# A change to a kernel

A Trainium2 kernel in Tile for eight cores. Each change is traced through the code before it is run; then its result is given, and at the end why.

## The inputs

From the reference program:

~~~python
kernel_name = 'mk_decoder_postln_d1_seqx_r8_c1697f'
~~~

The reference program's inputs, by name, type and shape, before any split over the cores:

~~~text
x: bfloat16 [8, 128, 128]
ctx_1024: bfloat16 [8, 128, 128]
mask_BxS2_ff0: bfloat16 [8, 128]
L0_attn_gate_w: bfloat16 [128, 1, 7]
L0_attn_gate_b: bfloat16 [128]
L0_attn_cand_w: bfloat16 [128, 1, 7]
L0_attn_cand_b: bfloat16 [128]
L0_attn_log_decay: bfloat16 [128]
L0_attn_out_w: bfloat16 [128, 128]
L0_attn_out_b: bfloat16 [128]
L0_attn_norm_w: bfloat16 [128]
L0_xattn_Wq: bfloat16 [128, 128]
L0_xattn_bq: bfloat16 [128]
L0_xattn_Wk: bfloat16 [128, 128]
L0_xattn_bk: bfloat16 [128]
L0_xattn_Wv: bfloat16 [128, 128]
L0_xattn_bv: bfloat16 [128]
L0_xattn_Wp: bfloat16 [128, 128]
L0_xattn_bp: bfloat16 [128]
L0_ffn_router_gate: bfloat16 [8, 128]
L0_ffn_w_gate: bfloat16 [8, 512, 128]
L0_ffn_router_up: bfloat16 [8, 128]
L0_ffn_w_up: bfloat16 [8, 512, 128]
L0_ffn_router_down: bfloat16 [8, 512]
L0_ffn_w_down: bfloat16 [8, 128, 512]
~~~

## The kernel

This version passes the check below.

~~~python
import math
import ml_dtypes
import numpy as np
from concourse import mybir
F32 = mybir.dt.float32
BF = mybir.dt.bfloat16
F16 = mybir.dt.float16
ALU = mybir.AluOpType
ACTF = mybir.ActivationFunctionType
AX = mybir.AxisListType
ET = mybir.EngineType
CAP = 3.3895e38
RMS_EPS = 1.1920929e-07
LN_EPS = 1e-05
C3 = ("core_a", "core_b", "hbm")
def input_shard_spec():
    return {
        "x": (C3, None, None),
        "ctx_1024": (C3, None, None),
        "mask_BxS2_ff0": (C3, None),
    }
def kernel(tc, ins, outs):
    nc = tc.nc
    out = outs[0]
    P = 128
    H = 16
    r = np.arange(P)
    d = r[None, :] - r[:, None]
    parts = [np.where(d > 0, -CAP, CAP), np.where(d < 0, -CAP, CAP), (r[:, None] // 8 == np.arange(H)[None, :])]
    cst = nc.inline_tensor(np.concatenate([np.asarray(a, np.float32) for a in parts], axis=1).astype(ml_dtypes.bfloat16), name="consts")
    cid = nc.inline_tensor(np.concatenate([np.eye(P), np.eye(P) - 1.0 / P], axis=1).astype(np.float32).astype(ml_dtypes.bfloat16), name="ident_c")
    with tc.sbuf_pool(name="c", bufs=1) as cp, tc.psum_pool(name="ps", bufs=8) as pp:
        def T(name, shape, dt=BF):
            return cp.tile(shape, dt, name=name)
        def PS(shape, dt=F32):
            return pp.tile(shape, dt, name="bank", tag="bank")
        xTp = T("xTp", [P, 160])
        xs_ = T("x_s", [P, P]); ctx = T("ctx", [P, P]); ow = T("ow", [P, P])
        con = T("con", [P, 2 * P + H]); idt = T("idt", [P, 2 * P])
        gw = T("gw", [P, 7]); cw = T("cw", [P, 7])
        gbr = T("gbr", [1, P]); cbr = T("cbr", [1, P])
        bvr = T("bvr", [1, P]); bpr = T("bpr", [1, P]); bqr = T("bqr", [1, P])
        ldec = T("ldec", [P, 1]); bk = T("bk", [P, 1]); obc = T("obc", [P, 1]); nwc = T("nwc", [P, 1]); bpl = T("bpl", [P, 1])
        wq = T("wq", [P, P]); wk = T("wk", [P, P]); wv = T("wv", [P, P]); wp = T("wp", [P, P])
        mcol = T("mcol", [P, 1]); mrow = T("mrow", [P, P])
        rgu = T("rgu", [16, P]); rdn = T("rdn", [8, 512])
        wg = [T("wg%d" % i, [P, 1024]) for i in range(4)]
        wu = [T("wu%d" % i, [P, 1024]) for i in range(4)]
        wd = [T("wd%d" % i, [P, 4, 512]) for i in range(2)]
        I = {k: v[tuple(slice(None) for _ in v.shape)] for k, v in ins.items()}
        row = lambda a: a.unsqueeze(0)
        col = lambda a: a.unsqueeze(1)
        sp, act, pool = nc.sync.dma_start, nc.scalar.dma_start, nc.gpsimd.dma_start
        ident = idt[:, 0:P]; cen = idt[:, P:2 * P]
        capq, capk = (con[:, P * i:P * i + P] for i in range(2))
        hm = con[:, 2 * P:2 * P + H]
        bI = lambda t, n: t.unsqueeze(1).to_broadcast([P, n, P])
        bW = lambda w, lo, n: w[:, lo:lo + n].unsqueeze(2).to_broadcast([P, n, P])
        SC = 1.0 / (8.0 ** 0.5)
        with tc.manual_schedule():
            sp(out=xs_[:], in_=I["x"][0])
            act(out=idt[:], in_=cid[:, :])
            nc.scalar.preload_act_table_set("exp_and_others")
            sp(out=gw[:], in_=I["L0_attn_gate_w"].rearrange("d o k -> d (o k)"))
            sp(out=cw[:], in_=I["L0_attn_cand_w"].rearrange("d o k -> d (o k)"))
            sp(out=ow[:], in_=I["L0_attn_out_w"])
            sp(out=nwc[:], in_=col(I["L0_attn_norm_w"]))
            sp(out=wq[:], in_=I["L0_xattn_Wq"])
            sp(out=obc[:], in_=col(I["L0_attn_out_b"]))
            sp(out=ctx[:], in_=I["ctx_1024"][0])
            sp(out=wk[:], in_=I["L0_xattn_Wk"])
            sp(out=wp[:], in_=I["L0_xattn_Wp"])
            sp(out=rgu[0:8, :], in_=I["L0_ffn_router_gate"])
            sp(out=rgu[8:16, :], in_=I["L0_ffn_router_up"])
            sp(out=bpl[:], in_=col(I["L0_xattn_bp"]))
            sp(out=bpr[:], in_=row(I["L0_xattn_bp"]))
            for i in range(4):
                nc.sync.dma_start_transpose(out=wg[i][:], in_=I["L0_ffn_w_gate"][2 * i:2 * i + 2].rearrange("e i h -> (e i) h"))
            for i in range(4):
                nc.sync.dma_start_transpose(out=wu[i][:], in_=I["L0_ffn_w_up"][2 * i:2 * i + 2].rearrange("e i h -> (e i) h"))
            for i in range(2):
                nc.sync.dma_start_transpose(out=wd[i][:], in_=I["L0_ffn_w_down"][4 * i:4 * i + 4].rearrange("e h i -> (e h) i"))
            pool(out=gbr[:], in_=row(I["L0_attn_gate_b"]))
            pool(out=cbr[:], in_=row(I["L0_attn_cand_b"]))
            pool(out=con[:], in_=cst[:, :])
            pool(out=ldec[:], in_=col(I["L0_attn_log_decay"]))
            pool(out=mrow[:], in_=I["mask_BxS2_ff0"].to_broadcast([P, P]))
            wz = T("wz", [P, 512])
            nc.vector.memset(wz[:], 0.0)
            nc.vector.memset(xTp[:, 0:16], 0.0)
            nc.vector.memset(xTp[:, 144:160], 0.0)
            ones = T("ones", [1, P]); halves = T("halves", [1, P])
            nhalf = T("nhalf", [P, 1], F32); epsq = T("epsq", [P, 1], F32)
            eps = T("eps", [P, 2], F32); ones32 = T("ones32", [1, P], F32); epc = T("epc", [1, 1], F32)
            nc.vector.memset(ones[:], 1.0)
            nc.vector.memset(halves[:], 0.5)
            nc.vector.memset(nhalf[:], -0.5)
            nc.vector.memset(epsq[:], LN_EPS)
            nc.vector.memset(eps[:, 0:1], RMS_EPS)
            nc.vector.memset(eps[:, 1:2], LN_EPS)
            nc.vector.memset(ones32[:], 1.0)
            nc.vector.memset(epc[:], math.sqrt(P * LN_EPS))
            vm = T("vm", [P, 17 * P])
            nc.vector.memset(vm[:], 0.0)
            onec = T("onec", [P, 2])
            nc.vector.memset(onec[:], 1.0)
            id16 = T("id16", [P, P], F16)
            def warm(n, w_=512):
                w = PS([P, 512])
                for _ in range(n):
                    nc.tensor.matmul(w[:, 0:w_], lhsT=wz[:, 0:P], rhs=wz[:, 0:w_], start=True, stop=True)
            S = [None] * 4; st = [None] * 4
            def qmask(j):
                S[j] = PS([P, 4, P])
                nc.tensor.matmul(S[j][:], lhsT=ident, rhs=bI(cmq[:], 4), start=True, stop=False)
            def kmask(j):
                st[j] = PS([P, 4, P])
                nc.tensor.matmul(st[j][:], lhsT=ident, rhs=bI(cmk[:], 4), start=True, stop=False)
            def rsqrt(dst, src, mul, eps_):
                t = T(dst.name + "_t", [P, 1], F32)
                nc.scalar.activation(t[:], src, ACTF.Ln, scale=mul, bias=eps_)
                return nc.scalar.activation(dst[:], t[:], ACTF.Exp, scale=-0.5)
            warm(5)
            xtp = PS([P, P], BF)
            nc.tensor.transpose(xtp[:], xs_[:], ident)
            gwh = T("gwh", [P, 7]); gwf = T("gwf", [P, 7], F32); cwf = T("cwf", [P, 7], F32); nwf = T("nwf", [P, 2], F32)
            dga = T("dga", [P, 4, P]); dgb = [T("dgb%d" % k, [P, P]) for k in range(3)]
            dca = T("dca", [P, 2, P]); dcb = T("dcb", [P, 4, P]); dcc = T("dcc", [P, P])
            xpT = T("xpT", [P, P], F16)
            owT = T("owT", [P, P]); ctxT = T("ctxT", [P, P]); own = T("own", [P, P], F16); inwc = T("inwc", [P, P], F16)
            xc = T("xc", [P, P], F32); xsq = T("xsq", [P, P], F32); ex2 = T("ex2", [P, 1], F32)
            wqc = T("wqc", [P, P], F16); wqn = T("wqn", [P, P], F16); owq = T("owq", [P, P], F16)
            bks = T("bks", [P, 1], F32); kT = T("kT", [P, P]); owTc = T("owTc", [P, P], F16)
            cmq = T("cmq", [P, P]); cmk = T("cmk", [P, P])
            tap = lambda k: xTp[:, 13 + k:13 + k + P]
            xT = xTp[:, 16:144]
            nc.vector.tensor_copy(xTp[:, 16:144], xtp[:])
            nc.vector.tensor_scalar(out=gwf[:], in0=gw[:], scalar1=0.5, scalar2=None, op0=ALU.mult)
            nc.vector.tensor_scalar(out=gwh[:], in0=gw[:], scalar1=0.5, scalar2=None, op0=ALU.mult)
            nc.vector.tensor_tensor(out=dga[:], in0=bI(ident, 4), in1=bW(gwh, 0, 4), op=ALU.mult)
            nc.vector.tensor_copy(cwf[:], cw[:])
            nc.vector.tensor_tensor(out=dca[:], in0=bI(ident, 2), in1=bW(cw, 4, 2), op=ALU.mult)
            nc.vector.tensor_copy(nwf[:, 0:1], nwc[:])
            nc.vector.tensor_copy(nwf[:, 1:2], obc[:])
            nc.vector.tensor_scalar(out=own[:], in0=ow[:], scalar1=nwf[:, 0:1], scalar2=0.5, op0=ALU.mult, op1=ALU.mult)
            nc.vector.tensor_scalar(out=xpT[:], in0=xtp[:], scalar1=nwf[:, 1:2], scalar2=None, op0=ALU.add)
            nc.vector.tensor_scalar(out=inwc[:], in0=cen, scalar1=nwf[:, 0:1], scalar2=None, op0=ALU.mult)
            nc.gpsimd.tensor_tensor(out=dcb[:], in0=bI(ident, 4), in1=bW(cw, 0, 4), op=ALU.mult)
            pool(out=mcol[:], in_=I["mask_BxS2_ff0"].rearrange("o s -> s o"))
            pool(out=bk[:], in_=col(I["L0_xattn_bk"]))
            pool(out=wv[:], in_=I["L0_xattn_Wv"])
            pool(out=bvr[:], in_=row(I["L0_xattn_bv"]))
            pool(out=bqr[:], in_=row(I["L0_xattn_bq"]))
            for k in range(3):
                nc.scalar.activation(dgb[k][:], ident, ACTF.Copy, scale=gwf[:, 4 + k:5 + k])
            nc.scalar.activation(dcc[:], ident, ACTF.Copy, scale=cwf[:, 6:7])
            conv = PS([P, 2, P]); xcp = PS([P, P]); trp = PS([P, P], BF); trc = PS([P, P], BF); wcp = PS([P, P]); ocp = PS([P, P])
            nc.tensor.matmul(conv[:, 0, :], lhsT=gbr[:], rhs=halves[:], start=True, stop=False)
            nc.tensor.matmul(conv[:, 1, :], lhsT=cbr[:], rhs=ones[:], start=False, stop=False)
            cv = lambda t, l, k, stop=False: nc.tensor.matmul(conv[:, t, :], lhsT=l, rhs=tap(k), start=False, stop=stop)
            nc.tensor.matmul(xcp[:], lhsT=xT, rhs=cen, start=True, stop=True)
            warm(1)
            cv(0, dgb[0][:], 4)
            nc.tensor.transpose(trp[:], ow[:], ident)
            cv(0, dgb[1][:], 5)
            for k in range(4):
                cv(0, dga[:, k, :], k)
            cv(0, dgb[2][:], 6)
            nc.tensor.matmul(wcp[:], lhsT=cen, rhs=wq[:], start=True, stop=True)
            for k in range(4):
                cv(1, dcb[:, k, :], k)
            for k in range(2):
                cv(1, dca[:, k, :], 4 + k)
            cv(1, dcc[:], 6, True)
            nc.tensor.transpose(trc[:], ctx[:], ident)
            nc.tensor.matmul(ocp[:], lhsT=own[:], rhs=cen, start=True, stop=True)
            decay = T("decay", [P, 1], F32)
            nc.scalar.activation(xsq[:], xcp[:], ACTF.Square, accum_out=ex2[:])
            nc.scalar.activation(owT[:], trp[:], ACTF.Copy, scale=0.5)
            nc.scalar.activation(decay[:], ldec[:], ACTF.Exp)
            nc.scalar.copy(xc[:], xcp[:])
            nc.scalar.copy(wqc[:], wcp[:])
            th = T("th", [P, 2, P], F32)
            nc.scalar.activation(th[:], conv[:], ACTF.Tanh)
            nc.scalar.preload_act_table_set("natural_log_exp_and_others")
            nc.vector.tensor_tensor(out=cmq[:], in0=capq, in1=mrow[:], op=ALU.min)
            nc.vector.tensor_copy(id16[:], ident)
            nc.vector.tensor_copy(ctxT[:], trc[:])
            kp = PS([P, P]); vp = PS([P, P])
            awx = PS([P, 2, P]); awp = awx[:, 0, :]; xwp = awx[:, 1, :]
            nc.tensor.matmul(awp, lhsT=own[:], rhs=wqc[:], start=True, stop=True)
            nc.tensor.matmul(xwp, lhsT=xT, rhs=wqc[:], start=True, stop=True)
            nc.tensor.matmul(kp[:], lhsT=wk[:], rhs=ctxT[:], start=True, stop=True)
            gated = T("gated", [P, P], F32)
            nc.vector.scalar_tensor_tensor(out=gated[:], in0=th[:, 0, :], scalar=1.0, in1=th[:, 1, :], op0=ALU.add, op1=ALU.mult)
            hT = T("hT", [P, P])
            nc.vector.tensor_tensor_scan(out=hT[:], data0=decay[:].to_broadcast([P, P]), data1=gated[:], initial=0.0, op0=ALU.mult, op1=ALU.add)
            nc.vector.tensor_copy(owTc[:], ocp[:])
            nc.vector.tensor_scalar(out=bks[:], in0=bk[:], scalar1=SC, scalar2=None, op0=ALU.mult)
            nc.vector.tensor_scalar(out=kT[:], in0=kp[:], scalar1=SC, scalar2=bks[:], op0=ALU.mult, op1=ALU.add)
            nc.vector.tensor_scalar(out=wqn[:], in0=wqc[:], scalar1=nwf[:, 0:1], scalar2=None, op0=ALU.mult)
            ya = PS([P, P]); yb = PS([P, P])
            nc.tensor.matmul(ya[:], lhsT=xpT[:], rhs=ident, start=True, stop=False)
            nc.tensor.matmul(yb[:], lhsT=xpT[:], rhs=inwc[:], start=True, stop=False)
            qmask(0)
            nc.tensor.matmul(ya[:], lhsT=hT[:], rhs=owT[:], start=False, stop=True)
            nc.tensor.matmul(yb[:], lhsT=hT[:], rhs=owTc[:], start=False, stop=True)
            rwp = PS([P, 16 + P], BF); rtp = rwp[:, 0:16]; wpTp = rwp[:, 16:16 + P]
            rT = T("rT", [P, 16]); wpT = T("wpT", [P, P], F32); rc = T("rc", [P, 16], F32); bp32 = T("bp32", [P, 1], F32)
            nc.tensor.transpose(rtp, rgu[:], ident[0:16, 0:16])
            nc.tensor.transpose(wpTp, wp[:], ident)
            qmask(1)
            sq = T("sq", [P, P], F32); ss = T("ss", [P, 1], F32); rr = T("rr", [P, 1], F32)
            nc.scalar.activation(sq[:], ya[:], ACTF.Square, accum_out=ss[:])
            rsqrt(rr, ss[:], 1.0 / P, eps[:, 0:1])
            xW = T("xW", [P, P], F16); ync = T("ync", [P, P], F32)
            scr = T("scr", [P, P], F32); scr2 = T("scr2", [P, P], F32)
            c2 = T("c2", [P, 1], F32); d2 = T("d2", [P, 1], F32)
            nc.vector.scalar_tensor_tensor(out=scr[:], in0=yb[:], scalar=2.0, in1=xc[:], op0=ALU.mult, op1=ALU.mult, accum_out=d2[:])
            nc.vector.tensor_copy(ync[:], yb[:])
            nc.vector.tensor_tensor(out=cmk[:], in0=capk, in1=mcol[:].to_broadcast([P, P]), op=ALU.min)
            nc.vector.scalar_tensor_tensor(out=scr2[:], in0=yb[:], scalar=1.0, in1=ync[:], op0=ALU.mult, op1=ALU.mult, accum_out=c2[:])
            nc.vector.tensor_copy(owq[:], awp)
            v1 = T("v1", [P, 2], F32); rs1 = T("rs1", [P, 1], F32)
            nc.vector.tensor_scalar(out=v1[:, 0:1], in0=c2[:], scalar1=rr[:], scalar2=d2[:], op0=ALU.mult, op1=ALU.add)
            nc.vector.tensor_scalar(out=v1[:, 1:2], in0=v1[:, 0:1], scalar1=rr[:], scalar2=ex2[:], op0=ALU.mult, op1=ALU.add)
            qw = T("qw", [P, P], F16)
            k16 = [T("k16_%d" % j, [P, 4, P]) for j in range(4)]
            for j in range(4):
                nc.gpsimd.tensor_tensor(out=k16[j][:], in0=bI(kT[:], 4), in1=bW(hm, 4 * j, 4), op=ALU.mult)
            pool(out=rdn[:], in_=I["L0_ffn_router_down"])
            nc.scalar.copy(rT[:], rtp)
            nc.scalar.copy(xW[:], xwp)
            nc.scalar.copy(wpT[:], wpTp)
            yrp = PS([P, P + 16]); ywp = yrp[:, 0:P]; rcp = yrp[:, P:P + 16]
            nc.tensor.matmul(ywp, lhsT=xpT[:], rhs=wqn[:], start=True, stop=False)
            nc.tensor.matmul(rcp, lhsT=cen, rhs=rT[:], start=False, stop=False)
            nc.tensor.matmul(ywp, lhsT=hT[:], rhs=owq[:], start=False, stop=True)
            kmask(0)
            qmask(2)
            kmask(1)
            nc.tensor.matmul(vp[:], lhsT=ctxT[:], rhs=wv[:], start=True, stop=False)
            nc.tensor.matmul(vp[:], lhsT=ones[:], rhs=bvr[:], start=False, stop=True)
            nc.scalar.copy(rc[:], rcp)
            nc.vector.scalar_tensor_tensor(out=qw[:], in0=ywp, scalar=rr[:], in1=xW[:], op0=ALU.mult, op1=ALU.add)
            rsqrt(rs1, v1[:, 1:2], 1.0 / P, eps[:, 1:2])
            nc.scalar.preload_act_table_set("exp_and_others")
            nc.scalar.copy(bp32[:], bpl[:])
            vdst = vm[:, 0:16 * 136].rearrange("p (h c) -> p h c", c=136)[:, :, 0:8]
            nc.vector.tensor_copy(vdst, vp[:].rearrange("p (h c) -> p h c", c=8))
            dr = T("dr", [P, P], F16)
            nc.vector.tensor_scalar(out=dr[:], in0=ident, scalar1=rs1[:], scalar2=None, op0=ALU.mult)
            kmask(2)
            qmask(3)
            nm = [T("nm%d" % j, [P, 4]) for j in range(4)]
            pT = [T("pT%d" % j, [P, 4, P]) for j in range(4)]
            qp = PS([P, P])
            nc.tensor.matmul(qp[:], lhsT=bqr[:], rhs=ones[:], start=True, stop=False)
            nc.tensor.matmul(qp[:], lhsT=qw[:], rhs=dr[:], start=False, stop=True)
            qT = T("qT", [P, P])
            wsum = T("wsum", [P, 1], F32); wpc = T("wpc", [P, P], F16); bsum = T("bsum", [1, 1], F32); bpc = T("bpc", [1, P], F16)
            nc.vector.tensor_copy(qT[:], qp[:])
            z1 = T("z1", [P, P], F32); x1 = T("x1", [P, P], F16)
            nc.vector.scalar_tensor_tensor(out=z1[:], in0=ync[:], scalar=rr[:], in1=xc[:], op0=ALU.mult, op1=ALU.add)
            def kq(j):
                for hh in range(4):
                    nc.tensor.matmul(st[j][:, hh, :], lhsT=k16[j][:, hh, :], rhs=qT[:], start=False, stop=False)
            def scores(j):
                nc.tensor.matmul(S[j][:], lhsT=qT[:], rhs=k16[j][:], start=False, stop=True)
            def expo(j):
                for hh in range(4):
                    nc.tensor.matmul(st[j][:, hh, :], lhsT=nm[j][:, hh:hh + 1].to_broadcast([P, P]), rhs=ident, start=False, stop=(hh == 3))
                nc.scalar.activation(pT[j][:], st[j][:], ACTF.Exp)
            rec = T("rec", [P, H], F32); rex = T("rex", [P, H, 8], F16)
            def totals(j):
                for hh in range(4):
                    t = sums[j // 3]; c = (4 * j + hh) % 12
                    nc.tensor.matmul(t[:, c:c + 1], lhsT=pT[j][:, hh, :], rhs=onec[:, 0:1], start=True, stop=True)
            def attend(j):
                for hh in range(4):
                    h = 4 * j + hh
                    nc.tensor.matmul(av[:], lhsT=vm[:, h * P:(h + 1) * P], rhs=pT[j][:, hh, :], start=(h == 0), stop=(h == 15))
            def recips(lo, n, t):
                nc.vector.reciprocal(rec[:, lo:lo + n], t[:])
                nc.vector.tensor_copy(rex[:, lo:lo + n, :], rec[:, lo:lo + n].unsqueeze(2).to_broadcast([P, n, 8]))
            scores(0)
            scores(1)
            kq(0)
            scores(2)
            scores(3)
            for j in range(4):
                nc.vector.tensor_reduce(out=nm[j][:], in_=S[j][:], axis=AX.X, op=ALU.max, negate=True)
            expo(0)
            kq(1)
            expo(1)
            kmask(3)
            kq(2)
            expo(2)
            kq(3)
            wrp = PS([P, 32]); wrh = T("wrh", [P, 16], F16); wrl = T("wrl", [P, 16], F16); bpR = T("bpR", [1, 16], F32)
            nc.tensor.matmul(wrp[:, 0:16], lhsT=wpT[:], rhs=rc[:], start=True, stop=True)
            nc.tensor.matmul(wrp[0:1, 16:32], lhsT=bp32[:], rhs=rc[:], start=True, stop=True)
            nc.vector.tensor_scalar(out=x1[:], in0=z1[:], scalar1=rs1[:], scalar2=None, op0=ALU.mult)
            nc.vector.tensor_copy(wrh[:], wrp[:, 0:16])
            nc.vector.tensor_copy(bpR[:], wrp[0:1, 16:32])
            nc.vector.tensor_tensor(out=wrl[:], in0=wrp[:, 0:16], in1=wrh[:], op=ALU.subtract)
            nc.vector.tensor_reduce(out=wsum[:], in_=wp[:], axis=AX.X, op=ALU.add)
            nc.vector.tensor_scalar(out=wsum[:], in0=wsum[:], scalar1=1.0 / P, scalar2=None, op0=ALU.mult)
            nc.vector.tensor_scalar(out=wpc[:], in0=wp[:], scalar1=wsum[:], scalar2=None, op0=ALU.subtract)
            nc.vector.tensor_reduce(out=bsum[:], in_=bpr[:], axis=AX.X, op=ALU.add)
            nc.vector.tensor_scalar(out=bsum[:], in0=bsum[:], scalar1=1.0 / P, scalar2=None, op0=ALU.mult)
            nc.vector.tensor_scalar(out=bpc[:], in0=bpr[:], scalar1=bsum[:], scalar2=None, op0=ALU.subtract)
            expo(3)
            av = PS([P, P]); sums = [PS([P, 12]), PS([P, 4])]
            totals(0)
            attend(0)
            totals(1)
            attend(1)
            x1Tp = PS([P, P], F16); x1T = T("x1T", [P, P], F16)
            nc.tensor.transpose(x1Tp[:], x1[:], id16[:])
            nc.scalar.copy(x1T[:], x1Tp[:])
            totals(2)
            attend(2)
            z2 = PS([P, P + 4]); z2t = PS([P, P]); lg = PS([P, 2, 8]); lgf = lg[:].rearrange("p r e -> p (r e)")
            nc.tensor.matmul(z2[:, 0:P], lhsT=id16[:], rhs=x1[:], start=True, stop=False)
            nc.tensor.matmul(z2t[:], lhsT=x1[:], rhs=id16[:], start=True, stop=False)
            totals(3)
            attend(3)
            recips(0, 12, sums[0])
            recips(12, 4, sums[1])
            nc.tensor.matmul(lgf, lhsT=x1T[:], rhs=rT[:], start=True, stop=False)
            nc.tensor.matmul(z2[:, P:P + 1], lhsT=ones32[:], rhs=epc[:], start=False, stop=False)
            nc.tensor.matmul(z2[:, 0:P], lhsT=ones[:], rhs=bpc[:], start=False, stop=False)
            nc.tensor.matmul(z2t[:], lhsT=bpc[:], rhs=ones[:], start=False, stop=False)
            nc.tensor.matmul(lgf, lhsT=ones32[:], rhs=bpR[:], start=False, stop=False)
            avs = T("avs", [P, P], F32); oT = T("oT", [P, P], F16); rB = PS([P, P])
            nc.scalar.copy(avs[:], av[:])
            nc.tensor.matmul(rB[:], lhsT=rex[:].rearrange("p h c -> p (h c)"), rhs=id16[:], start=True, stop=True)
            nc.vector.tensor_tensor(out=oT[:], in0=rB[:], in1=avs[:], op=ALU.mult)
            warm(1)
            nc.tensor.matmul(z2[:, 0:P], lhsT=oT[:], rhs=wpc[:], start=False, stop=True)
            nc.tensor.matmul(lgf, lhsT=oT[:], rhs=wrh[:], start=False, stop=False)
            nc.tensor.matmul(lgf, lhsT=oT[:], rhs=wrl[:], start=False, stop=True)
            nc.tensor.matmul(z2t[:], lhsT=wpc[:], rhs=oT[:], start=False, stop=True)
            rtd = PS([P, 32], BF); rTd = T("rTd", [P, 32])
            for c in range(4):
                nc.tensor.transpose(rtd[:, 8 * c:8 * c + 8], rdn[:, c * P:(c + 1) * P], ident[0:8, 0:8])
            warm(4)
            z2h = T("z2h", [P, P], F16)
            sq2 = T("sq2", [P, P + 1], F32); ss2 = T("ss2", [P, 1], F32); rsh = T("rsh", [P, 1], F32)
            nc.scalar.activation(sq2[:], z2[:, 0:P + 1], ACTF.Square, scale=2.0 / math.sqrt(P), accum_out=ss2[:])
            nc.gpsimd.tensor_tensor(out=rsh[:], in0=ss2[:], in1=nhalf[:], op=ALU.pow)
            nc.scalar.copy(z2h[:], z2t[:])
            m8 = T("m8", [P, 2, 8], F32); hs = T("hs", [P, 2, 1], F32); df = T("df", [P, 2, 8], F32)
            tr = T("tr", [P, 2, 8], F32); mk = T("mk", [P, 2, 8], F32); mkr = T("mkr", [P, 2, 8], F32); pm = T("pm", [P, 2, 8], F16)
            for r_ in range(2):
                nc.vector.max(out=m8[:, r_, :], in_=lg[:, r_, :])
            nc.vector.tensor_tensor(out=hs[:], in0=m8[:, :, 0:1], in1=m8[:, :, 1:2], op=ALU.add)
            nc.vector.tensor_tensor(out=mk[:], in0=lg[:], in1=m8[:, :, 1:2].to_broadcast([P, 2, 8]), op=ALU.is_ge)
            nc.vector.scalar_tensor_tensor(out=df[:], in0=lg[:], scalar=2.0, in1=hs[:].to_broadcast([P, 2, 8]), op0=ALU.mult, op1=ALU.subtract)
            nc.scalar.activation(tr[:], df[:], ACTF.Tanh, scale=rsh[:])
            nc.scalar.copy(rTd[:], rtd[:])
            nc.vector.tensor_scalar(out=mkr[:], in0=mk[:], scalar1=rsh[:], scalar2=None, op0=ALU.mult)
            nc.vector.scalar_tensor_tensor(out=pm[:], in0=tr[:], scalar=1.0, in1=mkr[:], op0=ALU.add, op1=ALU.mult)
            every = T("every", [P, 8, P])
            with tc.collective(replica_groups=[list(range(8))], shared_outs=[every[:]], sems=1) as cc:
                gp = [PS([P, 2, P]) for _ in range(2)]
                tg = T("tg", [P, 4, P], F32); sg = T("sg", [P, 4, P], F32)
                xeT = {}
                def expand(lo, n):
                    cB = PS([P, n, P])
                    x = T("xe%d" % lo, [P, n, P], F16)
                    for q in range(n):
                        i = lo + q
                        nc.tensor.matmul(cB[:, q, :], lhsT=pm[:, i // 8, i % 8:i % 8 + 1].to_broadcast([P, P]), rhs=id16[:], start=True, stop=True)
                        xeT[i] = x[:, q, :]
                    nc.vector.tensor_tensor(out=x[:], in0=cB[:], in1=bI(z2h[:], n), op=ALU.mult)
                wsl = lambda w, e, c: w[e // 2][:, (e % 2) * 512 + c * P:(e % 2) * 512 + (c + 1) * P]
                def gate(lo, n):
                    for e in range(lo, lo + n):
                        for c in range(4):
                            nc.tensor.matmul(gp[c // 2][:, c % 2, :], lhsT=wsl(wg, e, c), rhs=xeT[e], start=(e == 0 and c % 2 == 0), stop=(e == 7 and c % 2 == 1))
                expand(0, 2)
                expand(2, 3)
                expand(5, 3)
                x2f = T("x2f", [P, P], F32)
                gate(0, 2)
                expand(8, 4)
                gate(2, 3)
                expand(12, 4)
                gate(5, 3)
                nc.vector.tensor_scalar(out=x2f[:], in0=z2[:, 0:P], scalar1=rsh[:], scalar2=2.0, op0=ALU.mult, op1=ALU.mult)
                for b in range(2):
                    h2 = slice(2 * b, 2 * b + 2)
                    nc.scalar.activation(tg[:, h2, :], gp[b][:], ACTF.Tanh, scale=0.5)
                    nc.vector.scalar_tensor_tensor(out=sg[:, h2, :], in0=tg[:, h2, :], scalar=1.0, in1=gp[b][:], op0=ALU.add, op1=ALU.mult)
                nc.scalar.preload_act_table_set("natural_log_exp_and_others")
                it = [T("it%d" % c, [P, P]) for c in range(4)]
                u = [PS([P, P]) for c in range(4)]
                for c in range(4):
                    for e in range(4):
                        nc.tensor.matmul(u[c][:], lhsT=wsl(wu, e, c), rhs=xeT[8 + e], start=(e == 0), stop=False)
                for c in range(4):
                    for e in range(4, 8):
                        nc.tensor.matmul(u[c][:], lhsT=wsl(wu, e, c), rhs=xeT[8 + e], start=False, stop=(e == 7))
                    nc.vector.scalar_tensor_tensor(out=it[c][:], in0=u[c][:], scalar=0.5, in1=sg[:, c, :], op0=ALU.mult, op1=ALU.mult)
                dC = PS([P, 3, P]); dA = PS([P, 2, P]); dB = PS([P, 3, P]); lgd = PS([P, 8])
                def downC(c):
                    nc.tensor.matmul(dC[:], lhsT=it[c][:], rhs=wd[1][:, c, P:512], start=(c == 0), stop=(c == 3))
                def downA(c):
                    nc.tensor.matmul(dA[:], lhsT=it[c][:], rhs=wd[0][:, c, 0:256], start=(c == 0), stop=(c == 3))
                def downB(c):
                    nc.tensor.matmul(dB[:, 0:2, :], lhsT=it[c][:], rhs=wd[0][:, c, 256:512], start=(c == 0), stop=False)
                    nc.tensor.matmul(dB[:, 2, :], lhsT=it[c][:], rhs=wd[1][:, c, 0:P], start=False, stop=(c == 3))
                downC(0)
                downC(1)
                downC(2)
                for c in range(4):
                    nc.tensor.matmul(lgd[:], lhsT=it[c][:], rhs=rTd[:, 8 * c:8 * c + 8], start=(c == 0), stop=(c == 3))
                downC(3)
                for c in range(4):
                    downA(c)
                for c in range(4):
                    downB(c)
                m8d = T("m8d", [P, 8], F32); nmd = T("nmd", [P, 1], F32); exd = T("exd", [P, 8], F32); pd = T("pd", [P, 8], F32)
                nc.vector.tensor_reduce(out=nmd[:], in_=lgd[:], axis=AX.X, op=ALU.max, negate=True)
                nc.vector.max(out=m8d[:], in_=lgd[:])
                nc.scalar.activation(exd[:], lgd[:], ACTF.Exp, bias=nmd[:])
                sd = T("sd", [P, 1], F32); nv = T("nv", [P, 1], F32)
                nc.vector.scalar_tensor_tensor(out=pd[:], in0=lgd[:], scalar=m8d[:, 1:2], in1=exd[:], op0=ALU.is_ge, op1=ALU.mult, accum_out=sd[:])
                ep3 = T("ep3", [P, 1], F32); x2s = T("x2s", [P, P], F16)
                nc.gpsimd.tensor_tensor(out=x2s[:], in0=x2f[:], in1=sd[:].to_broadcast([P, P]), op=ALU.mult)
                nc.gpsimd.tensor_tensor(out=nv[:], in0=sd[:], in1=epsq[:], op=ALU.mult)
                nc.gpsimd.tensor_tensor(out=ep3[:], in0=nv[:], in1=sd[:], op=ALU.mult)
                ddA = T("ddA", [P, 2, P]); ddB = T("ddB", [P, 3, P]); ddC = [T("ddC%d" % e, [P, P]) for e in range(3)]
                z3 = PS([P, P])
                for e in range(3):
                    nc.scalar.activation(ddC[e][:], dC[:, e, :], ACTF.Copy, scale=pd[:, 5 + e:6 + e])
                nc.vector.tensor_tensor(out=ddA[:], in0=dA[:], in1=pd[:, 0:2].unsqueeze(2).to_broadcast([P, 2, P]), op=ALU.mult)
                nc.vector.tensor_tensor(out=ddB[:], in0=dB[:], in1=pd[:, 2:5].unsqueeze(2).to_broadcast([P, 3, P]), op=ALU.mult)
                nc.tensor.matmul(z3[:], lhsT=ident, rhs=ddC[0][:], start=True, stop=False)
                nc.tensor.matmul(z3[:], lhsT=id16[:], rhs=x2s[:], start=False, stop=False)
                nc.tensor.matmul(z3[:], lhsT=ident, rhs=ddC[1][:], start=False, stop=False)
                for e in range(2):
                    nc.tensor.matmul(z3[:], lhsT=ident, rhs=ddA[:, e, :], start=False, stop=False)
                nc.tensor.matmul(z3[:], lhsT=ident, rhs=ddC[2][:], start=False, stop=False)
                for e in range(3):
                    nc.tensor.matmul(z3[:], lhsT=ident, rhs=ddB[:, e, :], start=False, stop=(e == 2))
                st3 = T("st3", [P, 6], F32); mv3 = T("mv3", [P, 2], F32); rs3 = T("rs3", [P, 1], F32)
                nc.vector.bn_stats(out=st3[:], in_=z3[:])
                nc.vector.bn_aggr(out=mv3[:], in_=st3[:])
                rsqrt(rs3, mv3[:, 1:2], 1.0, ep3[:])
                o = T("o", [P, P])
                nc.vector.tensor_scalar(out=o[:], in0=z3[:], scalar1=mv3[:, 0:1], scalar2=rs3[:], op0=ALU.subtract, op1=ALU.mult)
                (recv,) = cc.sems
                cc.remote_dma_broadcast_einops(every[:], o[:], remote_sem=recv, repeat="R p f -> S p R f")
                cc.wait_inc(recv, 16, acquire=[every[:]])
        nc.sync.dma_start(out=out.rearrange("b s d -> s b d"), in_=every[:])
~~~

## The check

Each version is built for the chip and then run in the instruction-level simulator with its race detector on. The run must end, and the outputs must be finite and agree with the reference within bounds. A version can fail by a data race, a semaphore race, a deadlock, NaN or inf, wrong values, a read of memory that it has not written, or a refusal by the build. The simulator fills memory that was never written with NaN and refuses most reads of bytes that still belong to an earlier tile. Tile gives a tile its slot at its first write; tiles of one tag take their slots in the order in which the code first writes them, while other ready work may be reordered; a deadlock over slots is found when the kernel is built.

## Change 1, to the kernel above

~~~diff
--- before.py
+++ after.py
@@ -39,7 +39,7 @@
         con = T("con", [P, 2 * P + H]); idt = T("idt", [P, 2 * P])
         gw = T("gw", [P, 7]); cw = T("cw", [P, 7])
         gbr = T("gbr", [1, P]); cbr = T("cbr", [1, P])
-        bvr = T("bvr", [1, P]); bpr = T("bpr", [1, P]); bqr = T("bqr", [1, P])
+        bvr = T("bvr", [1, P]); bqr = T("bqr", [1, P])
         ldec = T("ldec", [P, 1]); bk = T("bk", [P, 1]); obc = T("obc", [P, 1]); nwc = T("nwc", [P, 1]); bpl = T("bpl", [P, 1])
         wq = T("wq", [P, P]); wk = T("wk", [P, P]); wv = T("wv", [P, P]); wp = T("wp", [P, P])
         mcol = T("mcol", [P, 1]); mrow = T("mrow", [P, P])
@@ -73,7 +73,6 @@
             sp(out=rgu[0:8, :], in_=I["L0_ffn_router_gate"])
             sp(out=rgu[8:16, :], in_=I["L0_ffn_router_up"])
             sp(out=bpl[:], in_=col(I["L0_xattn_bp"]))
-            sp(out=bpr[:], in_=row(I["L0_xattn_bp"]))
             for i in range(4):
                 nc.sync.dma_start_transpose(out=wg[i][:], in_=I["L0_ffn_w_gate"][2 * i:2 * i + 2].rearrange("e i h -> (e i) h"))
             for i in range(4):
@@ -131,7 +130,7 @@
             xc = T("xc", [P, P], F32); xsq = T("xsq", [P, P], F32); ex2 = T("ex2", [P, 1], F32)
             wqc = T("wqc", [P, P], F16); wqn = T("wqn", [P, P], F16); owq = T("owq", [P, P], F16)
             bks = T("bks", [P, 1], F32); kT = T("kT", [P, P]); owTc = T("owTc", [P, P], F16)
-            cmq = T("cmq", [P, P]); cmk = T("cmk", [P, P])
+            cmq = T("cmq", [P, P]); cmk = T("cmk", [P, P]); mcf = T("mcf", [P, 1], F32)
             tap = lambda k: xTp[:, 13 + k:13 + k + P]
             xT = xTp[:, 16:144]
             nc.vector.tensor_copy(xTp[:, 16:144], xtp[:])
@@ -146,8 +145,8 @@
             nc.vector.tensor_scalar(out=xpT[:], in0=xtp[:], scalar1=nwf[:, 1:2], scalar2=None, op0=ALU.add)
             nc.vector.tensor_scalar(out=inwc[:], in0=cen, scalar1=nwf[:, 0:1], scalar2=None, op0=ALU.mult)
             nc.gpsimd.tensor_tensor(out=dcb[:], in0=bI(ident, 4), in1=bW(cw, 0, 4), op=ALU.mult)
+            pool(out=bk[:], in_=col(I["L0_xattn_bk"]))
             pool(out=mcol[:], in_=I["mask_BxS2_ff0"].rearrange("o s -> s o"))
-            pool(out=bk[:], in_=col(I["L0_xattn_bk"]))
             pool(out=wv[:], in_=I["L0_xattn_Wv"])
             pool(out=bvr[:], in_=row(I["L0_xattn_bv"]))
             pool(out=bqr[:], in_=row(I["L0_xattn_bq"]))
@@ -186,7 +185,7 @@
             nc.vector.tensor_tensor(out=cmq[:], in0=capq, in1=mrow[:], op=ALU.min)
             nc.vector.tensor_copy(id16[:], ident)
             nc.vector.tensor_copy(ctxT[:], trc[:])
-            kp = PS([P, P]); vp = PS([P, P])
+            kp = PS([P, P])
             awx = PS([P, 2, P]); awp = awx[:, 0, :]; xwp = awx[:, 1, :]
             nc.tensor.matmul(awp, lhsT=own[:], rhs=wqc[:], start=True, stop=True)
             nc.tensor.matmul(xwp, lhsT=xT, rhs=wqc[:], start=True, stop=True)
@@ -210,6 +209,7 @@
             nc.tensor.transpose(rtp, rgu[:], ident[0:16, 0:16])
             nc.tensor.transpose(wpTp, wp[:], ident)
             qmask(1)
+            qmask(2)
             sq = T("sq", [P, P], F32); ss = T("ss", [P, 1], F32); rr = T("rr", [P, 1], F32)
             nc.scalar.activation(sq[:], ya[:], ACTF.Square, accum_out=ss[:])
             rsqrt(rr, ss[:], 1.0 / P, eps[:, 0:1])
@@ -218,7 +218,7 @@
             c2 = T("c2", [P, 1], F32); d2 = T("d2", [P, 1], F32)
             nc.vector.scalar_tensor_tensor(out=scr[:], in0=yb[:], scalar=2.0, in1=xc[:], op0=ALU.mult, op1=ALU.mult, accum_out=d2[:])
             nc.vector.tensor_copy(ync[:], yb[:])
-            nc.vector.tensor_tensor(out=cmk[:], in0=capk, in1=mcol[:].to_broadcast([P, P]), op=ALU.min)
+            nc.vector.tensor_scalar(out=cmk[:], in0=capk, scalar1=mcf[:], scalar2=None, op0=ALU.min)
             nc.vector.scalar_tensor_tensor(out=scr2[:], in0=yb[:], scalar=1.0, in1=ync[:], op0=ALU.mult, op1=ALU.mult, accum_out=c2[:])
             nc.vector.tensor_copy(owq[:], awp)
             v1 = T("v1", [P, 2], F32); rs1 = T("rs1", [P, 1], F32)
@@ -232,36 +232,37 @@
             nc.scalar.copy(rT[:], rtp)
             nc.scalar.copy(xW[:], xwp)
             nc.scalar.copy(wpT[:], wpTp)
-            yrp = PS([P, P + 16]); ywp = yrp[:, 0:P]; rcp = yrp[:, P:P + 16]
+            nc.scalar.copy(mcf[:], mcol[:])
+            side = PS([P, 3 * P + 16]); ywp = side[:, 0:P]; vp = side[:, P:2 * P]; qp = side[:, 2 * P:3 * P]; rcp = side[:, 3 * P:3 * P + 16]
             nc.tensor.matmul(ywp, lhsT=xpT[:], rhs=wqn[:], start=True, stop=False)
             nc.tensor.matmul(rcp, lhsT=cen, rhs=rT[:], start=False, stop=False)
-            nc.tensor.matmul(ywp, lhsT=hT[:], rhs=owq[:], start=False, stop=True)
+            nc.tensor.matmul(vp, lhsT=ctxT[:], rhs=wv[:], start=False, stop=False)
             kmask(0)
-            qmask(2)
             kmask(1)
-            nc.tensor.matmul(vp[:], lhsT=ctxT[:], rhs=wv[:], start=True, stop=False)
-            nc.tensor.matmul(vp[:], lhsT=ones[:], rhs=bvr[:], start=False, stop=True)
+            nc.tensor.matmul(ywp, lhsT=hT[:], rhs=owq[:], start=False, stop=False)
+            nc.tensor.matmul(vp, lhsT=ones[:], rhs=bvr[:], start=False, stop=False)
             nc.scalar.copy(rc[:], rcp)
             nc.vector.scalar_tensor_tensor(out=qw[:], in0=ywp, scalar=rr[:], in1=xW[:], op0=ALU.mult, op1=ALU.add)
             rsqrt(rs1, v1[:, 1:2], 1.0 / P, eps[:, 1:2])
             nc.scalar.preload_act_table_set("exp_and_others")
             nc.scalar.copy(bp32[:], bpl[:])
             vdst = vm[:, 0:16 * 136].rearrange("p (h c) -> p h c", c=136)[:, :, 0:8]
-            nc.vector.tensor_copy(vdst, vp[:].rearrange("p (h c) -> p h c", c=8))
+            nc.vector.tensor_copy(vdst, vp.rearrange("p (h c) -> p h c", c=8))
             dr = T("dr", [P, P], F16)
             nc.vector.tensor_scalar(out=dr[:], in0=ident, scalar1=rs1[:], scalar2=None, op0=ALU.mult)
+            qmask(3)
             kmask(2)
-            qmask(3)
+            kmask(3)
             nm = [T("nm%d" % j, [P, 4]) for j in range(4)]
             pT = [T("pT%d" % j, [P, 4, P]) for j in range(4)]
-            qp = PS([P, P])
-            nc.tensor.matmul(qp[:], lhsT=bqr[:], rhs=ones[:], start=True, stop=False)
-            nc.tensor.matmul(qp[:], lhsT=qw[:], rhs=dr[:], start=False, stop=True)
+            nc.tensor.matmul(qp, lhsT=bqr[:], rhs=ones[:], start=False, stop=False)
+            nc.tensor.matmul(qp, lhsT=qw[:], rhs=dr[:], start=False, stop=True)
             qT = T("qT", [P, P])
-            wsum = T("wsum", [P, 1], F32); wpc = T("wpc", [P, P], F16); bsum = T("bsum", [1, 1], F32); bpc = T("bpc", [1, P], F16)
-            nc.vector.tensor_copy(qT[:], qp[:])
+            wsum = T("wsum", [P, 1], F32); wpc = T("wpc", [P, P], F16); bpc = T("bpc", [1, P], F16)
+            nc.vector.tensor_copy(qT[:], qp)
             z1 = T("z1", [P, P], F32); x1 = T("x1", [P, P], F16)
             nc.vector.scalar_tensor_tensor(out=z1[:], in0=ync[:], scalar=rr[:], in1=xc[:], op0=ALU.mult, op1=ALU.add)
+            nc.vector.tensor_reduce(out=wsum[:], in_=wp[:], axis=AX.X, op=ALU.add)
             def kq(j):
                 for hh in range(4):
                     nc.tensor.matmul(st[j][:, hh, :], lhsT=k16[j][:, hh, :], rhs=qT[:], start=False, stop=False)
@@ -293,27 +294,23 @@
             expo(0)
             kq(1)
             expo(1)
-            kmask(3)
             kq(2)
             expo(2)
             kq(3)
-            wrp = PS([P, 32]); wrh = T("wrh", [P, 16], F16); wrl = T("wrl", [P, 16], F16); bpR = T("bpR", [1, 16], F32)
-            nc.tensor.matmul(wrp[:, 0:16], lhsT=wpT[:], rhs=rc[:], start=True, stop=True)
-            nc.tensor.matmul(wrp[0:1, 16:32], lhsT=bp32[:], rhs=rc[:], start=True, stop=True)
             nc.vector.tensor_scalar(out=x1[:], in0=z1[:], scalar1=rs1[:], scalar2=None, op0=ALU.mult)
-            nc.vector.tensor_copy(wrh[:], wrp[:, 0:16])
-            nc.vector.tensor_copy(bpR[:], wrp[0:1, 16:32])
-            nc.vector.tensor_tensor(out=wrl[:], in0=wrp[:, 0:16], in1=wrh[:], op=ALU.subtract)
-            nc.vector.tensor_reduce(out=wsum[:], in_=wp[:], axis=AX.X, op=ALU.add)
-            nc.vector.tensor_scalar(out=wsum[:], in0=wsum[:], scalar1=1.0 / P, scalar2=None, op0=ALU.mult)
-            nc.vector.tensor_scalar(out=wpc[:], in0=wp[:], scalar1=wsum[:], scalar2=None, op0=ALU.subtract)
-            nc.vector.tensor_reduce(out=bsum[:], in_=bpr[:], axis=AX.X, op=ALU.add)
-            nc.vector.tensor_scalar(out=bsum[:], in0=bsum[:], scalar1=1.0 / P, scalar2=None, op0=ALU.mult)
-            nc.vector.tensor_scalar(out=bpc[:], in0=bpr[:], scalar1=bsum[:], scalar2=None, op0=ALU.subtract)
+            nc.vector.scalar_tensor_tensor(out=wpc[:], in0=wsum[:].to_broadcast([P, P]), scalar=-1.0 / P, in1=wp[:], op0=ALU.mult, op1=ALU.add)
             expo(3)
             av = PS([P, P]); sums = [PS([P, 12]), PS([P, 4])]
             totals(0)
             attend(0)
+            wrp = PS([P, 32 + P]); wrh = T("wrh", [P, 16], F16); wrl = T("wrl", [P, 16], F16); bpR = T("bpR", [1, 16], F32)
+            nc.tensor.matmul(wrp[:, 0:16], lhsT=wpT[:], rhs=rc[:], start=True, stop=True)
+            nc.tensor.matmul(wrp[0:1, 16:32], lhsT=bp32[:], rhs=rc[:], start=True, stop=True)
+            nc.tensor.matmul(wrp[0:1, 32:32 + P], lhsT=bpl[:], rhs=cen, start=True, stop=True)
+            nc.scalar.copy(bpc[:], wrp[0:1, 32:32 + P])
+            nc.vector.tensor_copy(wrh[:], wrp[:, 0:16])
+            nc.vector.tensor_copy(bpR[:], wrp[0:1, 16:32])
+            nc.vector.tensor_tensor(out=wrl[:], in0=wrp[:, 0:16], in1=wrh[:], op=ALU.subtract)
             totals(1)
             attend(1)
             x1Tp = PS([P, P], F16); x1T = T("x1T", [P, P], F16)
@@ -404,14 +401,14 @@
                     for e in range(4, 8):
                         nc.tensor.matmul(u[c][:], lhsT=wsl(wu, e, c), rhs=xeT[8 + e], start=False, stop=(e == 7))
                     nc.vector.scalar_tensor_tensor(out=it[c][:], in0=u[c][:], scalar=0.5, in1=sg[:, c, :], op0=ALU.mult, op1=ALU.mult)
-                dC = PS([P, 3, P]); dA = PS([P, 2, P]); dB = PS([P, 3, P]); lgd = PS([P, 8])
+                dC = PS([P, 3, P]); dA = PS([P, 3, P]); dB = PS([P, 2, P]); lgd = PS([P, 8])
                 def downC(c):
                     nc.tensor.matmul(dC[:], lhsT=it[c][:], rhs=wd[1][:, c, P:512], start=(c == 0), stop=(c == 3))
                 def downA(c):
-                    nc.tensor.matmul(dA[:], lhsT=it[c][:], rhs=wd[0][:, c, 0:256], start=(c == 0), stop=(c == 3))
+                    nc.tensor.matmul(dA[:], lhsT=it[c][:], rhs=wd[0][:, c, 0:384], start=(c == 0), stop=(c == 3))
                 def downB(c):
-                    nc.tensor.matmul(dB[:, 0:2, :], lhsT=it[c][:], rhs=wd[0][:, c, 256:512], start=(c == 0), stop=False)
-                    nc.tensor.matmul(dB[:, 2, :], lhsT=it[c][:], rhs=wd[1][:, c, 0:P], start=False, stop=(c == 3))
+                    nc.tensor.matmul(dB[:, 0, :], lhsT=it[c][:], rhs=wd[0][:, c, 384:512], start=(c == 0), stop=False)
+                    nc.tensor.matmul(dB[:, 1, :], lhsT=it[c][:], rhs=wd[1][:, c, 0:P], start=False, stop=(c == 3))
                 downC(0)
                 downC(1)
                 downC(2)
@@ -432,20 +429,20 @@
                 nc.gpsimd.tensor_tensor(out=x2s[:], in0=x2f[:], in1=sd[:].to_broadcast([P, P]), op=ALU.mult)
                 nc.gpsimd.tensor_tensor(out=nv[:], in0=sd[:], in1=epsq[:], op=ALU.mult)
                 nc.gpsimd.tensor_tensor(out=ep3[:], in0=nv[:], in1=sd[:], op=ALU.mult)
-                ddA = T("ddA", [P, 2, P]); ddB = T("ddB", [P, 3, P]); ddC = [T("ddC%d" % e, [P, P]) for e in range(3)]
+                ddA = T("ddA", [P, 3, P]); ddB = T("ddB", [P, 2, P]); ddC = [T("ddC%d" % e, [P, P]) for e in range(3)]
                 z3 = PS([P, P])
                 for e in range(3):
                     nc.scalar.activation(ddC[e][:], dC[:, e, :], ACTF.Copy, scale=pd[:, 5 + e:6 + e])
-                nc.vector.tensor_tensor(out=ddA[:], in0=dA[:], in1=pd[:, 0:2].unsqueeze(2).to_broadcast([P, 2, P]), op=ALU.mult)
-                nc.vector.tensor_tensor(out=ddB[:], in0=dB[:], in1=pd[:, 2:5].unsqueeze(2).to_broadcast([P, 3, P]), op=ALU.mult)
+                nc.vector.tensor_tensor(out=ddA[:], in0=dA[:], in1=pd[:, 0:3].unsqueeze(2).to_broadcast([P, 3, P]), op=ALU.mult)
+                nc.vector.tensor_tensor(out=ddB[:], in0=dB[:], in1=pd[:, 3:5].unsqueeze(2).to_broadcast([P, 2, P]), op=ALU.mult)
                 nc.tensor.matmul(z3[:], lhsT=ident, rhs=ddC[0][:], start=True, stop=False)
                 nc.tensor.matmul(z3[:], lhsT=id16[:], rhs=x2s[:], start=False, stop=False)
                 nc.tensor.matmul(z3[:], lhsT=ident, rhs=ddC[1][:], start=False, stop=False)
-                for e in range(2):
+                for e in range(3):
                     nc.tensor.matmul(z3[:], lhsT=ident, rhs=ddA[:, e, :], start=False, stop=False)
                 nc.tensor.matmul(z3[:], lhsT=ident, rhs=ddC[2][:], start=False, stop=False)
-                for e in range(3):
-                    nc.tensor.matmul(z3[:], lhsT=ident, rhs=ddB[:, e, :], start=False, stop=(e == 2))
+                for e in range(2):
+                    nc.tensor.matmul(z3[:], lhsT=ident, rhs=ddB[:, e, :], start=False, stop=(e == 1))
                 st3 = T("st3", [P, 6], F32); mv3 = T("mv3", [P, 2], F32); rs3 = T("rs3", [P, 1], F32)
                 nc.vector.bn_stats(out=st3[:], in_=z3[:])
                 nc.vector.bn_aggr(out=mv3[:], in_=st3[:])
~~~

### Trace

Step 1. The diff, hunk by hunk.
- `bpr` and its DMA go.
- `mcf` [P,1] F32 is declared. The `bk` and `mcol` loads swap.
- The `vp` bank goes. `qmask(2)` moves directly after `qmask(1)`.
- `cmk` becomes `tensor_scalar` with `scalar1=mcf[:]`. An ACT copy fills `mcf`.
- `side` [P,400] F32 holds `ywp`, `vp`, `qp` and `rcp`, 1600 bytes of one bank.
- `kmask(3)` moves up to follow `qmask(3)` and `kmask(2)`, before the `qp` matmuls.
- The `wsum` reduce moves up, and `wpc` becomes one instruction.
- `wrp` grows to 160 columns and moves after `attend(0)`. `bpc` comes from `bpl` times `cen`.
- `dA` and `dB` are split 3/2 instead of 2/3, with `ddA`, `ddB` and the loops.

Step 2. Removed names. Is `bpr` still read? Its only readers were the `bsum` reduce and the `bpc` subtract, and both lines are gone. `bpc` is now written by `nc.scalar.copy(bpc[:], wrp[0:1, 32:32 + P])`, before `rhs=bpc[:]`. `bpl` is loaded by the sync queue. Every name on this path has a writer.

Step 3. `mcf`. Who writes it before `scalar1=mcf[:]`? The only writer is `nc.scalar.copy(mcf[:], mcol[:])`, which stands after `nc.scalar.copy(wpT[:], wpTp)`. The `cmk` instruction stands between `nc.vector.tensor_copy(ync[:], yb[:])` and the `scr2` line, so it is traced earlier. The tracker therefore sees a read with no writer in front, then a write that must come after that read. The read cannot take its value from the copy. This is a real fault: `mcf` is read before anything has written it. It stays open for ranking.

Step 4. Accumulation bits in `side`. Only the first `ywp` matmul has `start=True`. By the Trainium skill's page on PSUM, it clears the bits of the whole 2 KiB bank over the quadrants written, here all four. `rcp`, `vp` and `qp` then use `start=False` on disjoint columns 384..399, 128..255 and 256..383. The first write of each overwrites, and the second adds. No later `start=True` enters this bank. The sums are right.

Step 5. Collisions in `side`. ACT reads `rcp`, VectorE reads `ywp` and `vp`, and later PE writes `qp`. These are whole-bank conflicts between engines within one tile. Tile serialises same-bank pairs of two engines within a tensor, which closes the question.

Step 6. PSUM slots up to `side`. The pool is `bufs=8` with one tag. After the front tiles, first writes run: `awx`, `kp`, `ya`, `yb`, S0, `rwp`, S1, S2, `side`. `kp` ends with the `kT` instruction, whose inputs precede this point. The remaining live set is `awx`, `ya`, `yb`, S0, `rwp`, S1, S2, `side`, which is 8. It fits.

Step 7. Slots for `kmask(0)`, `kmask(1)` and `qmask(3)`. `ya` is released by the ACT Square. `rwp` is released by the `rT` and `wpT` copies. `yb` and `awx` are released by `scr2`, `owq` and `xW`. None needs a later PE instruction. Leaving `mcf` aside, st0 and st1 take slots, then S3 takes one. The live set is S0, S1, S2, S3, st0, st1, `side`, which is 7.

Step 8. `kmask(2)` takes the eighth slot. Then `kmask(3)` performs the first write of st3, with `start=True` into a new bank. Which of the eight can be free?
- S0..S3 each still await `scores(j)`, with `lhsT=qT[:]`, and then the `nm` reduce.
- st0..st2 still await `kq(j)`, which also reads `qT`, and then `expo(j)`.
- `side` still awaits `nc.tensor.matmul(qp, lhsT=bqr[:], rhs=ones[:], start=False, stop=False)`, the `qw` times `dr` matmul, and `nc.vector.tensor_copy(qT[:], qp)`.
So 4 + 3 + 1 = 8 are held, and st3 is a ninth tile.

Step 9. Can one be released while `kmask(3)` waits? `qT` needs the `qp` matmuls, and these stand after `kmask(3)` on TensorE. The block is under `with tc.manual_schedule():`, whose name points to the written order being kept. On that reading PE waits at st3 for a release that needs PE instructions behind it. The cycle is st3 slot, S or `side` release, `qT`, `qp` matmul, `kmask(3)`. Only if the builder moved the `qp` matmuls and `scores(0)` ahead of the blocked mask would S0 come free. The printed code does not show how the builder treats that.

Step 10. Comparison with the earlier order. There S0..S3, st0..st2 and `qp` are also 8, but `vp` and `yrp` had ended. `kmask(3)` stood after `expo(1)`, when `scores` and the `nm` reduces had already been issued and the S banks could be released. The count there closes at 8, whereas the moved line makes 9. The packing merged `vp` and `qp` with `yrp` but left one live `side` bank.

Step 11. Later slots. After `expo(3)`, the S and st banks drain. `av`, two `sums`, `wrp`, `x1Tp`, `z2`, `z2t` and `lg` make 8, with `wrp` and `x1Tp` released by ACT and VectorE reads. `rB` comes next and takes one of those. No further cycle appears.

Step 12. `wrp` contents. Three `start=True, stop=True` matmuls write disjoint columns, and clearing bits does not clear data. Nothing accumulates afterwards. `bpl` [P,1] against `cen` gives a centred [1,P] row, equal to bias minus mean. The size is 640 bytes.

Step 13. `wpc` is `wsum * (-1/P) + wp`, the same mean subtraction. The moved reduce reads `wp`, which the sync queue loaded. The operands all start at partition 0 in SBUF.

Step 14. Down projection. `dA` takes `wd[0]` columns 0..383, experts 0..2. `dB` takes columns 384..511, expert 3, and `wd[1]` columns 0..127, expert 4. The weights are `pd[:, 0:3]` and `pd[:, 3:5]`. Each `start=(c == 0)` clears once per bank, and the last `stop` is at e == 1. All eight experts are covered once.

Step 15. Weighing. Two faults stand. The `mcf` read precedes its only write; if the build lets it through, it shows only when the simulator runs. The ninth PSUM tile closes a wait cycle on TensorE, and such a slot deadlock is found when the kernel is built, so it is met before any simulated read. A build that orders a slotless read of `mcf` behind its own later write would also end in a cycle. The forecast is a slot deadlock at `kmask(3)`, with the unwritten `mcf` read as the next most likely first report.

Verdict before the run: it deadlocks (chance of passing: 3 in 100).

### Result

The version deadlocked.

~~~text
concourse.bass_interp.DeadlockException: Deadlock detected!
Tile bank_381 (needed by I-382, InstMatmult from kernel.py::117) is waiting for a slot of tag 'bank' (without tag= or offset=, a tile's tag is its name) of pool 'ps' (bufs=8); all of that tag's slots are held by bank_306, bank_317, bank_319, bank_357, bank_361, bank_363, bank_377, bank_379.
If the tiles on a line above must be live at the same time, raise bufs= for their tag or give some of them another tag.
Core 0, ins I-391, InstMatmult from kernel.py::258 deadlocked waiting for instruction I-382, InstMatmult from kernel.py::117 to start in instruction I-391
Core 0, ins I-392, InstMatmult from kernel.py::259 deadlocked waiting for instruction I-391, InstMatmult from kernel.py::258 to start in instruction I-392
Core 0, ins I-397, InstTensorCopy from kernel.py::262 deadlocked waiting for instruction I-392, InstMatmult from kernel.py::259 to complete in instruction I-397
Core 0, ins I-400, InstTensorScalarPtr from kernel.py::264 deadlocked waiting for instruction I-397, InstTensorCopy from kernel.py::262 to start in instruction I-400
Core 0, ins I-401, InstTensorReduce from kernel.py::265 deadlocked waiting for instruction I-400, InstTensorScalarPtr from kernel.py::264 to start in instruction I-401
Core 0, ins I-404, InstMatmult from kernel.py::270 deadlocked waiting for instruction I-397, InstTensorCopy from kernel.py::262 to complete in instruction I-404
Core 0, ins I-404, InstMatmult from kernel.py::270 deadlocked waiting for instruction I-392, InstMatmult from kernel.py::259 to start in instruction I-404
Core 0, ins I-405, InstMatmult from kernel.py::270 deadlocked waiting for instruction I-397, InstTensorCopy from kernel.py::262 to complete in instruction I-405
Core 0, ins I-405, InstMatmult from kernel.py::270 deadlocked waiting for instruction I-404, InstMatmult from kernel.py::270 to start in instruction I-405
[cut]
~~~

## Trying a fix

Steps 8 and 9 found it: bank_381 is st3, I-382 the `kmask(3)` matmul, and the eight held banks leave I-391, the first `qp` matmul, behind it. `kmask(3)` must follow `expo(1)`. Step 3's `mcf` read also needs its copy first.

~~~diff
--- before.py
+++ after.py
@@ -219,4 +219,5 @@
             nc.vector.scalar_tensor_tensor(out=scr[:], in0=yb[:], scalar=2.0, in1=xc[:], op0=ALU.mult, op1=ALU.mult, accum_out=d2[:])
             nc.vector.tensor_copy(ync[:], yb[:])
+            nc.scalar.copy(mcf[:], mcol[:])
             nc.vector.tensor_scalar(out=cmk[:], in0=capk, scalar1=mcf[:], scalar2=None, op0=ALU.min)
             nc.vector.scalar_tensor_tensor(out=scr2[:], in0=yb[:], scalar=1.0, in1=ync[:], op0=ALU.mult, op1=ALU.mult, accum_out=c2[:])
@@ -233,5 +234,4 @@
             nc.scalar.copy(xW[:], xwp)
             nc.scalar.copy(wpT[:], wpTp)
-            nc.scalar.copy(mcf[:], mcol[:])
             side = PS([P, 3 * P + 16]); ywp = side[:, 0:P]; vp = side[:, P:2 * P]; qp = side[:, 2 * P:3 * P]; rcp = side[:, 3 * P:3 * P + 16]
             nc.tensor.matmul(ywp, lhsT=xpT[:], rhs=wqn[:], start=True, stop=False)
@@ -253,5 +253,4 @@
             qmask(3)
             kmask(2)
-            kmask(3)
             nm = [T("nm%d" % j, [P, 4]) for j in range(4)]
             pT = [T("pT%d" % j, [P, 4, P]) for j in range(4)]
@@ -295,4 +294,5 @@
             kq(1)
             expo(1)
+            kmask(3)
             kq(2)
             expo(2)
~~~

Before the `qp` matmuls, S0..S3, st0..st2 and `side` fill exactly eight slots. The `qT` copy then ends `side`, so st3 has a slot after `expo(1)`. The `mcf` copy now precedes its reader and needs only the `mcol` load and earlier ACT work, so it adds no cycle. The remaining risk is in the parts that the deadlock hid, chiefly `side` being read before its last `stop=True`; hardware allows such synchronised reads, so a pass is likely. Chance of passing: 88 in 100.

The patched version stopped with an error in the simulator.

~~~text
concourse.bass_interp.WorkerFailure: Worker process crashed during simulation: 1 (exit code 1), 2 (exit code 1), 3 (exit code 1), 4 (exit code 1), 5 (exit code 1), 6 (exit code 1), 7 (exit code 1), 8 (exit code 1)
Worker 1 raised RuntimeError: Attempt to read from psum tensor bank_357 but that data is in the middle of an accumulation group.
(The other workers' errors are in this exception's `raised`, and on stderr.)
~~~

### A second try, on top of the first

The first fault is gone and another that it hid now shows. bank_357 was in the first message's list of holders and is likely `side`, since its number lies between those of S2 and st0. The message says that it was read inside an open accumulation group. The `ywp` matmul opens the group with `start=True`, and all five following matmuls into `side` up to the first `qp` matmul carry `stop=False`. The only `stop=True` is on the `qw` matmul, behind the `rc`, `qw` and `vdst` reads. The change set this off by making the last `ywp` and `bvr` matmuls `stop=False`. The repair here closes the group at the `bvr` matmul, the last before those reads, and gives `qp` its own group. Its `start=True` clears bits, not data, and nothing adds to the other columns later.

~~~diff
--- before.py
+++ after.py
@@ -241,5 +241,5 @@
             kmask(1)
             nc.tensor.matmul(ywp, lhsT=hT[:], rhs=owq[:], start=False, stop=False)
-            nc.tensor.matmul(vp, lhsT=ones[:], rhs=bvr[:], start=False, stop=False)
+            nc.tensor.matmul(vp, lhsT=ones[:], rhs=bvr[:], start=False, stop=True)
             nc.scalar.copy(rc[:], rcp)
             nc.vector.scalar_tensor_tensor(out=qw[:], in0=ywp, scalar=rr[:], in1=xW[:], op0=ALU.mult, op1=ALU.add)
@@ -255,5 +255,5 @@
             nm = [T("nm%d" % j, [P, 4]) for j in range(4)]
             pT = [T("pT%d" % j, [P, 4, P]) for j in range(4)]
-            nc.tensor.matmul(qp, lhsT=bqr[:], rhs=ones[:], start=False, stop=False)
+            nc.tensor.matmul(qp, lhsT=bqr[:], rhs=ones[:], start=True, stop=False)
             nc.tensor.matmul(qp, lhsT=qw[:], rhs=dr[:], start=False, stop=True)
             qT = T("qT", [P, P])
~~~

The passing kernel read `rcp` after its own `stop=False` matmul once `ywp` had closed the same bank, so one stop on the bank, after those matmuls and ahead of the reads, suffices here. All reads of `ywp`, `vp` and `rcp` stand before the `qp` matmuls, and same-bank pairs of two engines are serialised, so the new group should open after them. The `wrp` and down-projection groups close before their reads. The slot count stays the same; a fault further on that has not run yet is the remaining risk. Chance of passing: 88 in 100.

The patched version passed the check.

The run confirms both patches together; the patched version was not run on a chip. Moving `kmask(3)` cures the slot cycle and gives up its early issue; just after the `qT` copy was another place for it, so the first try's "must follow `expo(1)`" was too strict. The second patch only quiets the check: the reads were already synchronised and the sums right, and the new flags leave the sums as they were. The first try's "so a pass is likely" missed that the simulator refuses such a read. The `mcf` move was never run alone.

## Why change 1 failed

The deciding rule is the check's: a tile takes its slot at its first write, in code order, so where each engine keeps its written order, as under `tc.manual_schedule()` here, a write that finds all eight slots held must wait for a release that does not stand behind it on TensorE. Before the change, `scores(j)` and the `nm` reduces stood ahead of `kmask(3)`, so S banks could end.

The second fault is a matter of groups. The simulator refused a read of a PSUM tile whose accumulation group was open. Before the change, `ywp` and `vp` each ended with `stop=True` ahead of their reads, and `rcp` was read after the stop on `ywp` in the same bank. The merged bank lost both stops. By the Trainium skill's page on PSUM, the last-matmul flag has no observable effect on trn2 and hardware allows a synchronised read of a partial sum, so this refusal belongs to the check.

On a chip. The build stops while the instructions are being ordered, so no program exists and nothing reaches a chip.

The trace in hindsight. The forecast was right, and step 8 decided it. Step 4 is false for one region: "The first write of each overwrites, and the second adds". `rcp` gets a single matmul, while `vp` and `qp` get two each. Its sums are right, but it tested only the written-bits and not whether the group was closed before the reads, which is the fault that the second run showed. Step 9 left the builder's treatment of the order open; the message settles it. Step 3's fault, `mcf` read by `cmk` before its only writer, was never run: the patched version puts the copy directly before the `cmk` line.

To carry over. When a first write of a pooled PSUM tile moves earlier in a fixed order, list the tiles still held there and ask whether at least one of them can be released without an instruction that stands behind that write on the same engine. Merging short-lived tiles into one bank keeps that bank held until the last part is read, and this check also refuses a read of a part whose accumulation group is still open.
